# A change to a kernel

A Trainium2 kernel in Tile. Each change is traced through the code before it is run; then its result is given, and at the end why.

## The inputs

From the reference program:

~~~python
kernel_name = 'mk_xattn_ffn_d1_seqx_r4_3b9cda'
~~~

The reference program's inputs, by name, type and shape:

~~~text
x: float32 [8, 256, 512]
ctx_2048: float32 [8, 256, 512]
mask_Bx1x2048_fk1: float32 [8, 1, 512]
L0_xattn_Wq: float32 [256, 256]
L0_xattn_bq: float32 [256]
L0_xattn_Wk: float32 [256, 256]
L0_xattn_bk: float32 [256]
L0_xattn_Wv: float32 [256, 256]
L0_xattn_bv: float32 [256]
L0_ffn_router_w: float32 [8, 512]
L0_ffn_shared_gate: float32 [352, 512]
L0_ffn_shared_up: float32 [352, 512]
L0_ffn_shared_down: float32 [512, 352]
L0_ffn_w_gate: float32 [8, 352, 512]
L0_ffn_w_up: float32 [8, 352, 512]
L0_ffn_w_down: float32 [8, 512, 352]
~~~

## The kernel

This version passes the check below. Parts that the changes do not touch are left out, as marked.

~~~python
from collections import deque
from contextlib import ExitStack
import concourse.bass as bass
import concourse.tile as tile
from concourse import mybir
from concourse.masks import make_identity, make_upper_triangular
from concourse._compat import with_exitstack
F32 = mybir.dt.float32
BF16 = mybir.dt.bfloat16
I32 = mybir.dt.int32
AF = mybir.ActivationFunctionType
ALU = mybir.AluOpType
AX = mybir.AxisListType
PSUM = bass.MemoryType.PSUM
P = 128
B, C, T = 8, 256, 512
HEADS, HD = 16, 16
E, I = 8, 352
# ... lines 19 to 23 left out
NG = 4
NSTEP = 4
NB = B - 1
NS = 2 * B
ROWS = NS * P
NOWHERE = 2 * ROWS
NT = 2 * NS + E - 1
# ... lines 31 to 37 stand in the diff
    tc: tile.TileContext,
    x: bass.AP,
    src: bass.AP,
    mask: bass.AP,
    Wq: bass.AP,
    bq: bass.AP,
    Wk: bass.AP,
    bk: bass.AP,
    Wv: bass.AP,
    bv: bass.AP,
    router_w: bass.AP,
    shared_gate: bass.AP,
    shared_up: bass.AP,
    shared_down: bass.AP,
    w_gate: bass.AP,
    w_up: bass.AP,
    w_down: bass.AP,
    out: bass.AP,
):
    nc = tc.nc
    ctx.enter_context(tc.manual_schedule())
    def pool(name, bufs, **kw):
        return ctx.enter_context(tc.tile_pool(name=name, bufs=bufs, **kw))
    const = pool("const", 1)
    wts = pool("wts", 1)
    one = pool("one", 1)
    two = pool("two", 2)
    three = pool("three", 3)
# ... lines 66 to 71 stand in the diff
    ps_m = pool("ps_m", 2, space=PSUM)
    ring = deque([1, 2, 0])
    ENDING = [False]
    def bank(shape, dt, name, own=False):
        ring.rotate(-1)
        i = 0 if own else ring[-1]
        if i == 0:
            return ps_m.tile(shape, dt, tag="long", name=name, bufs=1)
        if i in (3, 4):
            return ps_s.tile(shape, dt, tag=f"s{i - 2}", name=name)
        if i == 5:
            return ps_av.tile(shape, dt, tag="av", name=name)
        return ps_m.tile(shape, dt, tag="mm", name=name)
# ... lines 85 to 98 left out
    S = {}
    def load_batch(b):
        mb = one.tile([P, T], F32, tag="mb", name=f"mb{b}")
        nc.sync.dma_start(out=mb, in_=mask[b, 0].partition_broadcast(P))
        ct = one.tile([P, 2, T], F32, tag="ctx", name=f"ctx{b}")
        nc.sync.dma_start(out=ct, in_=src[b].rearrange("(h p) t -> p h t", p=P))
        S[b].update({"mb": mb, "ctx": ct})
    def load_x(b):
        xt = three.tile([P, 2, T], F32, tag="x", name=f"x{b}")
        nc.sync.dma_start(out=xt, in_=x[b].rearrange("(h p) t -> p h t", p=P))
        S[b] = {"x": xt}
    def load_square(W, queue=nc.scalar):
        nat = five.tile([P, 2, C], F32, tag="acc", name="wnat")
        queue.dma_start(out=nat, in_=W.rearrange("(o p) c -> p o c", p=P))
        return nat
    S[0] = {
        "x": three.tile([P, 2, T], F32, tag="x", name="x0"),
        "mb": one.tile([P, T], F32, tag="mb", name="mb0"),
        "ctx": one.tile([P, 2, T], F32, tag="ctx", name="ctx0"),
    }
    mrow = three.tile([P, T], F32, tag="e", name="mrow")
    bflat = three.tile([4, P], F32, tag="e", name="bflat")
    rnat = three.tile([E, T], F32, tag="e", name="rnat")
    nc.vector.memset(mrow, 0.0)
    top = const.tile([P, P], F32, name="top")
    nc.vector.memset(top, 0.0)
    nc.vector.memset(top[:1, :], 1.0)
    for i in range(2):
        nc.sync.dma_start(out=S[0]["x"][:, i, :], in_=x[0, i * P : i * P + P, :])
# ... lines 128 to 131 left out
    for i in range(2):
        nc.sync.dma_start(out=S[0]["ctx"][:, i, :], in_=src[0, i * P : i * P + P, :])
    wv_nat = load_square(Wv, nc.sync)
    nc.sync.dma_start(out=rnat, in_=router_w)
    ident = const.tile([P, P], F32, name="ident")
    make_identity(nc, ident)
    rowis = const.tile([P, 32], F32, name="rowis")
    nc.vector.tensor_reduce(rowis, ident.rearrange("p (j r) -> p r j", j=4), AX.X, ALU.add)
    alpha = const.tile([P, 2, 2, NG // 2], F32, name="alpha")
    beta = const.tile([P, 2, 2], F32, name="beta")
    mine = const.tile([P, 2], F32, name="mine")
    mhalf = const.tile([P, 1], F32, name="mhalf")
    nc.gpsimd.memset(mhalf, -0.5)
    rank = const.tile([P, E], F32, name="rank")
    identb = const.tile([P, P], BF16, name="identb")
    before = const.tile([P, P], BF16, name="before")
    onesb = const.tile([P, P], BF16, name="onesb")
    base0 = const.tile([P, E], F32, name="base0")
# ... lines 150 to 156 stand in the diff
    HZ = []
    for i in range(2):
        HZ.append(const.tile([P, I], BF16, name=f"hz{i}"))
    bvb = const.tile([P, C], F32, name="bvb")
    NM = []
# ... lines 162 to 169 stand in the diff
    ACC = [[dram.tile([P, T], F32, name=f"accd{b}_{tt}") for tt in range(2)] for b in range(NB - 1)]
    scattered, FETCHED, LATE_ROWS = {}, [], []
    def scatter(to, rows, what, **bounds):
        i = nc.gpsimd.indirect_dma_start(
            to[:, :], bass.IndirectOffsetOnAxis(ap=rows, axis=0), what, None, **bounds
        ).ins
        for j in FETCHED if to is xs else ():
            tc.declare_no_dep(i, j, reason="these tiles hold rows of other batches alone")
        if to is xs and FETCHED:
# ... lines 179 to 185 stand in the diff
        nc.vector.memset(terms, 0.0)
        for a in range(2):
            r = HD * (1 - a)
            R0, R1, R2 = (rowis[:, r + i : r + i + 1] for i in range(3))
            nc.vector.tensor_reduce(mine[:, a : a + 1], rowis[:, HD * a : HD * a + HD], AX.X, ALU.add)
            nc.vector.tensor_scalar(beta[:, 0, a : a + 1], R0, -BIG, None, ALU.mult)
            nc.vector.tensor_add(beta[:, 1, a : a + 1], R0, R1)
            for R, big in ((R1, -BIG), (R0, BIG)):
                nc.vector.scalar_tensor_tensor(
                    terms[:, 0, a], R.to_broadcast([P, 2]), big, terms[:, 0, a], ALU.mult, ALU.add
                )
            nc.vector.tensor_sub(terms[:, 1, a], terms[:, 1, a], R1.to_broadcast([P, 2]))
            nc.vector.tensor_sub(beta[:, 1, a : a + 1], beta[:, 1, a : a + 1], R2)
    def bias_terms():
# ... lines 200 to 202 left out
        def spread_out():
            for side in range(2):
                for a in range(2):
                    nc.vector.scalar_tensor_tensor(
                        alpha[:, side, a], pt[:, side], mine[:, a : a + 1], terms[:, side, a], ALU.mult, ALU.add
# ... lines 208 to 211 left out
    WvT = wts.tile([P, 2, C], F32, name="WvT")
# ... lines 213 to 228 left out
    def weight_thunks():
        def up_rows(W, dst, ic):
            i0, n = ICH[ic]
            nat = five.tile([P, T], F32, tag="acc", name="wnat")
            nc.sync.dma_start(out=nat[:n, :], in_=W[i0 : i0 + n, :])
            def go():
                pt = ps_m.tile([P, NKC, P], F32, tag="mm", name="pt")
                for kc in range(NKC):
                    nc.tensor.transpose(pt[:, kc, :n], nat[:n, kc * P : (kc + 1) * P], ident[:n, :n])
                nc.scalar.copy(dst[:, :, i0 : i0 + n], pt[:, :, :n])
            return go
        def down_rows(W, dst, hc):
            nat = five.tile([P, I], F32, tag="acc", name="wnat")
            nc.sync.dma_start(out=nat, in_=W[hc * P : (hc + 1) * P, :])
            def go():
                pt = ps_m.tile([P, 3, P], F32, tag="mm", name="pt")
                for ic, (i0, n) in enumerate(ICH):
                    nc.tensor.transpose(pt[:n, ic, :], nat[:, i0 : i0 + n], ident)
                cols = slice(hc * P, (hc + 1) * P)
                nc.scalar.copy(dst[:, 0:2, cols], pt[:, 0:2, :])
                nc.scalar.copy(dst[: ICH[2][1], 2, cols], pt[: ICH[2][1], 2, :])
            return go
        def of(gate, up, down, gu, d):
# ... lines 252 to 256 left out
        todo = list(of(shared_gate, shared_up, shared_down, sguT, sdT))
        ahead = deque()
# ... lines 259 to 263 left out
    def expert_weights():
        flat = lambda t: t.rearrange("a c -> (a c)").rearrange("(n m) -> n m", n=16)
        def cast(e, i):
            W, to = ((w_gate, gu16[e, 0]), (w_up, gu16[e, 1]), (w_down, d16[e]))[i]
# ... lines 268 to 285 left out
    def mask_context(b, engine=nc.gpsimd):
# ... lines 287 to 300 left out
    def project_v(b, sc):
# ... lines 302 to 308 left out
        ps = ps_m.tile([P, C], F32, tag="mm", name="psv")
        def product(kc):
            multiply(ps, ct[:, kc, sc * P : (sc + 1) * P], WvT[:, kc, :], start=(kc == 0), stop=(kc == 1))
        def rows():
# ... lines 313 to 319 left out
    def whole_v(b, sc):
        product, rows = project_v(b, sc)
# ... lines 322 to 326 left out
    def extra_rows(G, side, engine, which=(0, 1)):
        b, g = divmod(G, NG)
        if True:
            for a in which:
                t = three.tile([P, T], F32, tag="extra", name=f"extra{side}_{G + a}")
                at, be = alpha[:, side, a, g // 2 : g // 2 + 1], beta[:, side, a : a + 1]
# ... lines 333 to 337 left out
    def project_qk(G, side):
        b, g = divmod(G, NG)
        W, rhs = ((WqT, S[b]["xm"]), (WkT, S[b]["ctx"]))[side]
        ps = ps_m.tile([P, T], F32, tag="mm", name="psk" if side else "psq")
# ... lines 342 to 346 left out
        def rows(a):
# ... lines 348 to 354 left out
    def row_max(G, tci, half, tag="s1", later=False):
        q, k = QK[G]
        ps = ps_s.tile([P, 2, T], F32, tag=tag, name=tag)
# ... lines 358 to 360 left out
        if G:
            c0 = 8 * half + tci
            to = NM[G % 2][:, c0 : c0 + 5 : 4]
        else:
            c0 = 64 * half + HD + 2
            to = nm_first[:, tci, c0 : c0 + 33 : 32]
# ... lines 367 to 372 left out
        ps = ps_m.tile([P, T], F32, tag="mm", name="psn")
# ... lines 374 to 376 left out
    def take_max(G):
# ... lines 378 to 380 left out
        def go():
            r = HD * (1 - G % 2) + 2
            for i in range(4):
                (nc.scalar if G == last - 1 and i % 2 else nc.sync).dma_start(
                    out=q[r : r + 97 : 32, :].rearrange("j (c i t) -> i j c t", i=4, t=32)[i],
                    in_=turned[32 * i : 32 * i + 16, :],
                )
# ... lines 388 to 390 left out
    def exp_scores(G, sc, half, tag="s2"):
# ... lines 392 to 394 left out
        ps = ps_s.tile([P, 2, T], F32, tag=tag, name="s2")
# ... lines 396 to 401 left out
        elif home == "x":
            e = three.tile([P, 2, T], F32, tag="x", name="e")
        else:
            e = two.tile([P, 4, 2, 4, 3, HD], F32, tag="V", name="e")
# ... lines 406 to 409 left out
    def attend(G, sc):
        b, g = divmod(G, NG)
        V = S[b]["V"]
        if sc == 0:
            if G < last - 1:
                AVT[G] = ps_av.tile([P, T], F32, tag="av", name="av")
            else:
                AVT[G] = bank([P, T], F32, "av", True)
        et = ET.pop((G, sc))
# ... lines 419 to 428 left out
    def turn_sums(G):
        u = one.tile([P, BLOCKS, 2, HD], F32, tag="u", name=f"u{G}")
        nc.vector.transpose(u.rearrange("p n o d -> p (n o d)"), AVT.pop(G))
        UT[G] = u
    OT = {}
    def divide(G):
        b, g = divmod(G, NG)
        c, a = divmod(g, 2)
        u = UT.pop(G)
        if a == 0:
            OT[b, c] = one.tile([P, BLOCKS, 2, HD], F32, tag="O", name=f"O{G}")
        rd = two.tile([P, BLOCKS, 1], F32, tag="rd16", name="rd")
        nc.vector.reciprocal(rd[:, :, 0], u[:, :, 1 - a, 0])
        nc.vector.tensor_mul(rd[:, :, 0], rd[:, :, 0], mturn[:, b * BLOCKS : (b + 1) * BLOCKS])
        nc.vector.tensor_mul(OT[b, c][:, :, a, :], u[:, :, a, :], rd.to_broadcast([P, BLOCKS, HD]))
    def residual(b, tt, engine=nc.gpsimd):
        s = S[b]
        acc = five.tile([P, T], F32, tag="acc", name=f"acc{b}_{tt}")
        nc.vector.transpose(acc, OT.pop((b, tt)).rearrange("p n o d -> p (n o d)"))
        engine.tensor_add(acc, acc, s["x"][:, tt, :])
        s["acc", tt] = acc
    def token_stats(b, tt):
        S[b]["tstats", tt] = norm_stats(S[b]["acc", tt])
    def token_norm(b, tt, engine=nc.gpsimd):
        s = S[b]
        acc = s["acc", tt]
        mv, rs = s.pop(("tstats", tt))
        xn = one.tile([P, T], F32, tag="rd", name="xn")
        engine.tensor_scalar(xn, acc, mv[:, 0:1], rs, ALU.subtract, ALU.mult)
        engine.tensor_add(acc, acc, xn)
        s["xn", tt] = xn
    LATE = {}
    def late(tag, n=4):
        if tag not in LATE:
            LATE[tag] = one.tile([P, n, T], BF16, tag=tag, name="late_" + tag)
        return LATE[tag]
    def turn_tokens(b, tt):
        s = S[b]
        xn = s.pop(("xn", tt))
        if tt == 0:
            s["xT"] = two.tile([P, NKC, C], F32, tag="xT", name=f"xT{b}")
        ps = bank([P, NKC, P], F32, "pst", True) if ENDING[0] else ps_m.tile([P, NKC, P], F32, tag="mm", name="pst")
        for kc in range(NKC):
            nc.tensor.transpose(ps[:, kc, :], xn[:, kc * P : (kc + 1) * P], ident)
        cols = slice(tt * P, (tt + 1) * P)
        nc.scalar.copy(s["xT"][:, :, cols], ps)
        s["xn", tt] = xn
        if b == B - 1:
# ... lines 477 to 484 stand in the diff
        rank2 = rank.rearrange("p (o e) -> p o e", o=1).to_broadcast([P, n, E])
        both = one.tile([P, 2, n, E], F32, tag=f"r{n}_hit", name="hit")
        t = {}
        def sm(nm, k=E, dt=F32):
            t[nm] = one.tile([P, n, k], dt, tag=f"r{n}_" + nm, name=nm)
            return t[nm]
        def logits():
            ps = bank([P, n, E], F32, "psr", True) if ENDING[0] else ps_m.tile([P, n, E], F32, tag="mm", name="psr")
            for i, tt in enumerate(tts):
                cols = slice(tt * P, (tt + 1) * P)
                if "logT" in S[b]:
                    nc.tensor.transpose(ps[:, i, :], S[b]["logT"][:, cols], ident[:E, :E])
                else:
                    for kc in range(NKC):
                        nc.tensor.matmul(
                            ps[:, i, :], S[b]["xT"][:, kc, cols], sguT[:, 1, kc, I:],
# ... lines 501 to 503 left out
        def largest():
            nc.vector.reduce_max(sm("m", 1)[:, :, 0], t["w"], axis=AX.X)
        def shift():
# ... lines 507 to 509 left out
        def total():
            nc.vector.reduce_sum(sm("m", 1)[:, :, 0], t["w"], axis=AX.X)
# ... lines 512 to 515 left out
        def best(i):
            nc.vector.reduce_max(sm("best", 1)[:, :, 0], t["w" if i == 0 else "left"], axis=AX.X)
        def hit(i):
            t[i] = both[:, i]
            nc.vector.tensor_tensor(t[i], t["w" if i == 0 else "left"], wide(t["best"]), ALU.is_equal)
        def ranked(i):
            nc.vector.tensor_mul(t[i], t[i], rank2)
        def first(i):
            nc.vector.reduce_max(sm("first", 1)[:, :, 0], t[i], axis=AX.X)
        def only(i):
            nc.vector.tensor_tensor(t[i], t[i], wide(t["first"]), ALU.is_equal)
        def left():
            nc.vector.scalar_tensor_tensor(sm("left"), t[0], -2.0, t["w"], ALU.mult, ALU.add)
        def of_choice(x):
            return x.rearrange("p (o t) e -> p o t e", o=1).to_broadcast([P, 2, n, E])
        def rounded():
            nc.vector.tensor_copy(sm("comb16", dt=BF16), t["w"])
        def parts():
# ... lines 534 to 550 stand in the diff
            h16 = t["h16"]
            t["ps"] = ps = bank([P, n + 1, E], F32, "psc", True) if ENDING[0] else ps_m.tile([P, n + 1, E], F32, tag="mm", name="psc")
            for i in range(n + 1):
                for j in range(min(i + 1, n)):
                    nc.tensor.matmul(
                        ps[:, i], before if i == j else onesb, h16[:, j], start=(j == 0), stop=(j == min(i, n - 1))
                    )
        def counted():
            start, ps = NEXT[0], t["ps"]
            nc.vector.tensor_tensor(
                sm("row"), ps[:, :n], start.rearrange("p (o e) -> p o e", o=1).to_broadcast([P, n, E]), ALU.add
            )
            NEXT[0] = two.tile([P, E], F32, tag="r_next", name="next")
            nc.vector.tensor_add(NEXT[0], start, ps[:, n])
        def rows():
            t["part"] = part = one.tile([P, 2, n, E], F32, tag=f"r{n}_part", name="part")
            nc.vector.tensor_mul(part, both, of_choice(t["row"]))
# ... lines 568 to 584 stand in the diff
            logits, largest, shift, total, share_of, weights, *pick(0),
            of(first, 0), of(only, 0), left, *pick(1), of(first, 1), of(only, 1),
# ... lines 587 to 596 stand in the diff
        count = SIZES[part]
        packed8, packed3 = (count + 7) // 8, (count + 2) // 3
        sm = lambda nm, n: one.tile([P] + n, F32, tag="m_" + nm, name=nm)
        t = {}
        row8 = lambda x: x.rearrange("p (o e) -> p o e", o=1)
        col = lambda x: x.rearrange("p (n o) -> p n o", o=1)
# ... lines 603 to 605 left out
        def scaled():
            nc.vector.tensor_scalar(t["n"], t["n"], 1.0 / P, -1.0 if part == 0 else 0.0, ALU.mult, ALU.add)
        def over():
            t["full"] = full = sm("wide", [E, NS])
            thr = row8(tv[:, :NS]).to_broadcast([P, E, NS])
            nc.vector.tensor_tensor(
                full, col(t["n"]).to_broadcast([P, E, NS]), thr, ALU.is_ge if part == 0 else ALU.is_gt
            )
        def tiles():
            nc.vector.reduce_sum(t["n"], t["full"], axis=AX.X)
            if part == 1:
                nc.vector.tensor_sub(t["n"], t["n"], M["done"])
        def upto_each():
            t["part"] = sm("part", [E, E])
            nc.vector.tensor_mul(t["part"], upto, row8(t["n"]).to_broadcast([P, E, E]))
        def ends():
            t["end"] = end = sm("end", [E])
            nc.vector.reduce_sum(end, t["part"], axis=AX.X)
        def shifts():
            t["shift"] = shift = sm("shift", [E])
            nc.vector.tensor_sub(shift, t["end"], t["n"])
            if part == 1:
                nc.vector.tensor_sub(shift, shift, M["done"])
            nc.vector.scalar_tensor_tensor(shift, shift, float(P), base0, ALU.mult, ALU.subtract)
        def passed():
            t["past"] = past = sm("wide", [count, E - 1])
            nc.vector.tensor_tensor(
                past, row8(t["end"][:, : E - 1]).to_broadcast([P, count, E - 1]),
                col(tv[:, :count]).to_broadcast([P, count, E - 1]), ALU.is_le,
            )
        def experts():
            e = t["e"] = sm("e", [packed8, 8])
            nc.vector.memset(e, 0.0)
            nc.vector.reduce_sum(e.rearrange("p a i -> p (a i)")[:, :count], t["past"], axis=AX.X)
        def rows():
            step = sm("step", [E - 1])
            nc.vector.tensor_sub(step, t["shift"][:, 1:], t["shift"][:, : E - 1])
            past = t["past"]
            nc.vector.tensor_mul(past, past, row8(step).to_broadcast([P, count, E - 1]))
        def row_of():
            r3 = t["r3"] = sm("r", [packed3, 3])
            nc.vector.memset(r3, 0.0)
            r = M["r", part] = r3.rearrange("p a i -> p (a i)")[:, :count]
            nc.vector.reduce_sum(r, t["past"], axis=AX.X)
# ... lines 650 to 656 stand in the diff
            p = sm("p3", [packed3])
            nc.vector.reduce_sum(p, packed, axis=AX.X)
            M["row", part] = ri = one.tile([P, packed3], I32, tag="m_ri", name="ri")
            nc.vector.tensor_copy(ri, p)
        def packed_experts():
            e = t["e"]
            nc.vector.tensor_mul(e, e, row8(eights).to_broadcast([P, packed8, 8]))
            M["e", part] = ei = one.tile([P, packed8], I32, tag="m_ei", name="ei")
            p = sm("p", [packed8])
            nc.vector.reduce_sum(p, e, axis=AX.X)
            nc.vector.tensor_copy(ei, p)
        def covered():
            M["done"] = done = sm("done", [E])
            nc.vector.tensor_scalar(t["end"], t["end"], float(SURE), None, ALU.min)
            nc.vector.tensor_copy(done, t["end"])
            nc.vector.tensor_sub(done[:, 1:], done[:, 1:], t["end"][:, : E - 1])
        return (
            [held, scaled, over, tiles, upto_each, ends, shifts, passed, experts, rows, row_of, bounded, packed_rows],
            [packed_experts] + [covered] * (part == 0),
        )
# ... lines 677 to 683 stand in the diff
                return
# ... lines 685 to 716 stand in the diff
        def numbers(what, n, engine, top):
            why = "experts and rows are bounded where they are counted"
            _, v = nc.values_load_multi_w_load_instructions(
                what[0:1, 0:n], engines=(engine,), min_val=0, max_val=top,
                skip_runtime_bounds_check_because=why,
            )
            return v
        def experts(part):
            EIGHT[part].extend(numbers(M["e", part], (SIZES[part] + 7) // 8, mybir.EngineType.PE, 8**8 - 1))
        def weights_of(t, W, n, at):
# ... lines 727 to 729 left out
            return cols[:, bass.ds(FIRST[t, per] + at, n)]
        def find(t, per):
            part, i = of_part(t)
            v, i = EIGHT[part][i // 8], i % 8
# ... lines 734 to 737 left out
        def gate_up_of(t):
            xT = XT.pop(t)
            pg = bank([P, I], F32, "eg")
            pu = bank([P, I], F32, "eu")
# ... lines 742 to 749 left out
            th = two.tile([P, I], F32, tag="th", name="eth")
            nc.scalar.activation(th, pg, AF.Tanh, scale=0.5)
            nc.vector.scalar_tensor_tensor(HZ[t % 2], th, 1.0, pu, ALU.add, ALU.mult)
            fetch(t + AHEAD)
        def turn_h(t):
            ps = bank([P, 3, P], BF16, "pht")
            for ic, (i0, n) in enumerate(ECH):
                nc.tensor.transpose(ps[:, ic, :], HZ[t % 2][:, i0 : i0 + n], identb)
            HT[t] = two.tile([P, 3, P], BF16, tag="hT", name="hT")
            evacuate(HT[t], ps)
        def down_of(t):
            ht = HT.pop(t)
# ... lines 762 to 772 stand in the diff
                if t < end:
                    todo.append((1.3, lambda t=t: gate_up_of(t)))
                if first + 2 <= t:
                    todo.append((0.7, lambda t=t: down_of(t - 2)))
# ... lines 777 to 783 stand in the diff
            [four.tile([P, T], F32, tag=tag, name="again") for tag in "qk" for _ in range(3)]
        )
        for _ in range(3):
            e = three.tile([P, 2, T], F32, tag="e", name="again2")
            room.extend(e[:, i, :] for i in range(2))
        byrow = zs.rearrange("(r c) t -> r c t", c=2)
        Z = []
        def rooms(pool, tag, n, tiles=1):
            for _ in range(tiles):
                z = pool.tile([P, n, 2, T], BF16, tag=tag, name="z_" + tag)
                Z.extend(z[:, j] for j in range(n))
        def all_rooms():
            rooms(two, "V", 3, 2)
            rooms(three, "extra", 1, 3)
            rooms(two, "xT", 2)
            rooms(three, "x", 2, 2)
# ... lines 800 to 806 stand in the diff
            nc.sync.dma_start(out=Z[n], in_=byrow[n * P : (n + 1) * P])
        def add(n):
            b, tt = halves[n]
            a = S[b]["acc", tt]
            ps = bank([P, T], F32, "pz")
# ... lines 812 to 815 left out
        n = range(NS)
        return (
            deque(lambda of=of: again(*of) for of in halves[: 2 * (NB - 1)]),
            deque(lambda i=i: results(i) for i in n), add, lambda n, c: Z[n][:, c, :],
        )
    def shared_units(b, own):
        s, t = S[b], {}
        n = ICH[2][1]
        more = E if b < B - 1 else 0
        def product(ps, m, ic, more=0):
# ... lines 826 to 832 left out
        def gate():
            th = two.tile([P, 2, C], F32, tag="th", name="th")
            nc.scalar.activation(th, t[0], AF.Tanh, scale=0.5)
            t["th"] = th
        def first(ic=slice(0, 2)):
            nc.vector.scalar_tensor_tensor(t["h"][:, ic, :], t["th"][:, ic, :], 1.0, t[1][:, ic, :], ALU.add, ALU.mult)
        def rest(m):
            if m == 0:
                t["h"] = one.tile([P, 3, C], F32, tag="hs", name="h")
                t["gu"] = bank([P, 2, C], F32, "pgu", own)
                return product(t["gu"][:n, m, :], m, 2)
            return product(t["gu"][: n + more, m, :], m, 2, more)
        def last():
            th = two.tile([P, C], F32, tag="th", name="th")
            nc.scalar.activation(th[:n, :], t["gu"][:n, 0, :], AF.Tanh, scale=0.5)
            nc.vector.scalar_tensor_tensor(t["h"][:n, 2, :], th[:n, :], 1.0, t["gu"][:n, 1, :], ALU.add, ALU.mult)
            if more:
                s["logT"] = logT = one.tile([E, C], F32, tag="logT", name="logT")
                nc.scalar.copy(logT, t["gu"][n : n + E, 1, :])
        def part(m, ic):
            if ic == 0:
                t[m] = bank([P, 2, C], F32, "pg" if m == 0 else "pu", own)
            return product(t[m][:, ic, :], m, ic)
        def fine(begin, end=None):
            todo = []
            def go(kc):
                if kc == 0:
                    todo.extend(begin())
                todo[kc]()
                if kc == NKC - 1 and end:
                    end()
            return [(0.43, lambda kc=kc: go(kc)) for kc in range(NKC)]
        def down(tt, ic, half=None):
            i0, n = ICH[ic]
            if ic == 0 and not half:
                if (b, tt) == (B - 1, 1):
                    t["y"] = ps_av.tile([P, T], F32, tag="av", name="psy")
                else:
                    t["y"] = bank([P, T], F32, "psy", b != NB - 1)
            cols = slice(None) if half is None else slice(half * T // 2, (half + 1) * T // 2)
            multiply(
                t["y"][:, cols], t["h"][:n, ic, tt * P : (tt + 1) * P], sdT[:n, ic, cols],
                start=(ic == 0), stop=(ic == 2 and b < B - 1),
            )
            if b == B - 1:
# ... lines 878 to 880 left out
            if half == 1 and (ic == 2 or ic == 1 and halfway):
                acc = s["acc", tt]
# ... lines 883 to 886 left out
                nc.vector.scalar_tensor_tensor(acc[:, cols], t["y"][:, cols], 0.5, acc[:, cols], ALU.mult, ALU.add)
                if ic == 2 and b < NB - 1:
                    nc.sync.dma_start(out=ACC[b][tt], in_=acc)
            elif ic == 2 and half is None:
                acc = s["acc", tt]
                nc.vector.scalar_tensor_tensor(acc, t["y"], 0.5, acc, ALU.mult, ALU.add)
                if b < NB - 1:
                    nc.sync.dma_start(out=ACC[b][tt], in_=acc)
        def final(tt):
            acc, y = s["acc", tt], t["y", tt]
            for c in range(2):
                nc.tensor.matmul(y, twice, own_results(2 * b + tt, c), start=False, stop=(c == 1))
            for i, queue in enumerate((nc.sync, nc.scalar)):
                cols = slice(i * T // 2, (i + 1) * T // 2)
                nc.vector.scalar_tensor_tensor(acc[:, cols], y[:, cols], 0.5, acc[:, cols], ALU.mult, ALU.add)
                queue.dma_start(out=out[b, tt * P : (tt + 1) * P, cols], in_=acc[:, cols])
# ... lines 903 to 914 left out
    last = B * NG
    LEAD = 2
    STEPS = 8 * NG
    SHARED = [
        (10, 1), (11, 3), *((n, 1) for n in range(12, 25)), (25, 2), (26, 1), *((n, 1) for n in range(29, 32)),
        *((STEPS + n, 1) for n in range(5)), (STEPS + 5, 2), (STEPS + 6, 1), (STEPS + 7, 3), (STEPS + 8, 1),
        (STEPS + 9, 1),
# ... lines 922 to 934 stand in the diff
        items = [go[1] if isinstance(go, tuple) else go for go in items]
        for n, count in at:
            while len(plan) <= n:
                plan.append([])
            for _ in range(count):
                plan[n].append(items.pop(0))
# ... lines 941 to 945 left out
    def square(nat, dst, scale, *where):
        pt = turn_square(nat, *where).rearrange("p k (c o) -> p k c o", c=2)
        if scale == 1.0:
            nc.scalar.copy(dst, pt)
        else:
            nc.scalar.mul(dst, pt, scale)
    s0 = S[0]
    s0["xm"] = one.tile([P, 2, T], F32, tag="xm", name="xm0")
    def shifted(i):
        mv, rs = s0["stats", i]
        nc.vector.scalar_tensor_tensor(
            s0["xm"][:, i, :], s0["x"][:, i, :], mv[:, 0:1], s0["mb"], ALU.subtract, ALU.mult
# ... lines 958 to 963 left out
    ps = ps_m.tile([P, T], F32, tag="mm", name="psm")
    nc.tensor.matmul(ps, top, mrow, start=True, stop=True)
# ... lines 966 to 999 left out
    for e in range(E):
        nc.gpsimd.memset(rank[:, e : e + 1], float(E - e))
    nc.gpsimd.tensor_copy(identb, ident)
    make_upper_triangular(nc, before, 1.0, diag=False)
    nc.gpsimd.memset(onesb, 1.0)
    nc.gpsimd.memset(upto, 0.0)
    for e in range(E):
        nc.gpsimd.memset(base0[:, e : e + 1], float(ROWS * e))
        nc.gpsimd.memset(upto[:, e, : e + 1], 1.0)
# ... lines 1009 to 1016 stand in the diff
    nc.sync.dma_start(out=mnat, in_=mask.rearrange("b o (c p) -> (b o c) p", p=P))
    mcol = const.tile([P, B * 4], F32, name="mcol")
    mturn = const.tile([P, B * BLOCKS], F32, name="mturn")
    mwide = two.tile([P, 4, 32], F32, tag="th", name="mwide")
    nc.sync.dma_start(
        out=mwide, in_=mask.rearrange("b o (n t) -> (b o n) t", t=32).rearrange("p (o t) -> p o t", o=1).to_broadcast([P, 4, 32])
# ... lines 1023 to 1025 left out
    for r in range(8):
        row_max(0, r // 2, r % 2, ("s1", "s2")[r % 2])
        if r % 2:
            weights.pop(0)[1]()
        else:
            busy(2 if r > 2 else 0)
        if r == 0:
            pt = ps_m.tile([P, B * 4], F32, tag="long", name="pt", bufs=1)
            nc.tensor.transpose(pt, mnat, ident[: B * 4, : B * 4])
# ... lines 1035 to 1039 left out
            nc.tensor.transpose(pt, mwide.rearrange("p j t -> p (j t)"), ident)
            nc.scalar.copy(mturn, pt)
        elif r == 5:
            turn_router()
    best = row_max(1, 0, 0, "s1", True)
    busy(2)
# ... lines 1046 to 1065 stand in the diff
        2: {6: residual, 7: token_stats, 8: token_norm, 9: turn_tokens, 10: round_tokens},
    }
    LAST_FFN = {3: residual, 5: token_stats}
    LATER, NEWV = {}, {}
    SPARE.update({(last - 2, 3, 0): "x", (last - 1, 1, 0): "x", (last - 1, 3, 0): "V"})
    V_AT = {
# ... lines 1072 to 1077 left out
    def project_pair(G):
        at = 8 * (G - 2)
        sides = {}
        def put(n, go):
            project.setdefault(at + n, []).append(go)
        def part(n, side, kc):
            def go():
                if kc == 0:
                    sides[side] = project_qk(G, side)
                sides[side][0](kc)
            put(n, go)
        def rows(n, side, a):
            put(n, lambda: sides[side][1](a))
        extra = lambda n, side: put(n, lambda: extra_rows(G, side, nc.gpsimd))
        def whole(side, places):
            for kc, n in enumerate(places[:2]):
                part(n, side, kc)
            for a, n in enumerate(places[2:]):
                rows(n, side, a)
# ... lines 1097 to 1112 left out
    for b in range(B):
        plan = later + [[] for _ in range(STEPS - len(later))]
        if b == 0:
            spread(plan, clears, [(n, 1) for n in range(8, 45) if n % 8 != 4])
            spread(plan, weights, [(11, 1), (13, 1), (15, 1), (27, 1), (29, 1), (31, 1)])
        if 1 <= b <= 4:
            for n in range(6):
                plan[5 * n + 1].append(casts.pop(0))
        if 2 <= b <= 5:
            for n in range(6):
                plan[(9, 12, 16, 20, 25, 28)[n]].append(turns.pop(0))
        if b == NB - 1:
            for n in range(4):
                plan[4 * n + 18].append(lambda n=n: nc.gpsimd.memset(dT[: 3 * P - I, 2 * n : 2 * n + 2, 2], 0.0))
        if 0 < b < B - 1:
            spread(plan, route(b - 1), ROUTE)
            units, early = shared_units(b - 1, True)
            spread(plan, units, SHARED)
            plan[28].append(early)
        elif b == B - 1:
            units, early = shared_units(b - 1, True)
# ... lines 1134 to 1149 stand in the diff
        plan = plan[:STEPS]
        for g in range(NG):
            G = NG * b + g
            for h in range(8):
                st, half = divmod(h, 2)
                short = G == 0 and h < 6
                R = 8 * (G + 1) + h + LEAD - short
                if (G or h) and R // 8 < last:
                    row_max(R // 8, (R % 8) // 2, R % 2)
                largest = take_max(G + 1) if h == 7 - LEAD and G + 1 < last and not short else None
                final = R // 8 >= last
                if not final:
                    exp_scores(G, st, half if short else 1 - half)
# ... lines 1163 to 1165 left out
                if 0 < b and 8 * g + h == (17 if b < B - 1 else 15):
                    plan[8 * g + h].pop(0)()
# ... lines 1168 to 1176 left out
                if G > 0:
# ... lines 1178 to 1182 left out
                    if b == pb == B - 1 and pg == 1:
# ... lines 1184 to 1188 left out
                    if LATER.get(8 * G + h, (0, turn_tokens))[1] is not turn_tokens:
                        LATER.pop(8 * G + h)[0]()
                n = 8 * g + h
                if b + 2 < B:
# ... lines 1193 to 1196 left out
                if b + 1 < B:
# ... lines 1198 to 1205 left out
                    elif n in V_AT:
                        for sc, kc in V_AT[n]:
# ... lines 1208 to 1211 left out
                            else:
                                NEWV.pop(sc)[1]()
# ... lines 1214 to 1219 left out
                for go in project.pop(8 * G + h, ()):
                    go()
                for go in plan[8 * g + h]:
                    go()
                if 8 * G + h in LATER:
                    LATER.pop(8 * G + h)[0]()
# ... lines 1226 to 1230 left out
    tiles, units = deque(tiles), deque(units)
    def some(todo, n):
        for _ in range(min(n, len(todo))):
            go = todo.popleft()
            (go[1] if isinstance(go, tuple) else go)()
    attend(last - 1, NSTEP - 1)
    turn_sums(last - 1)
    ring.extend([3, 4, 5])
    ENDING[0] = True
    some(units, 6)
    experts(0)
    some(tiles, 1)
# ... lines 1243 to 1263 stand in the diff
        for go in AT.get(n, ()):
            go()
        some(short, PARTS.get(n, 0))
        if again and (n < 9 or n > 20 and n % 3 == 0):
            again.popleft()()
        n += 1
    assert not short and not again
    more, final = shared_units(B - 1, False)
    nc.gpsimd.tensor_scalar(twice, identb, 2.0, None, ALU.mult)
    fill = deque(more)
    some(fill, 2)
    some(tiles, 2)
    some(fill, 2)
    some(tiles, 1)
# ... lines 1278 to 1281 left out
    for n in range(2 * NB):
# ... lines 1283 to 1285 left out
        add(n)
# ... lines 1287 to 1292 left out
_OUTS = [((B, C, T), "float32")]
def kernel(**inputs):
# ... lines 1295 to 1301 left out
    for name in _INS:
        a = _np.ascontiguousarray(inputs[name])
        arrays[f"in_{name}_dram"] = a
        args.append(nc.dram_tensor(f"in_{name}_dram", a.shape, _mybir.dt.from_np(a.dtype), kind="ExternalInput").ap())
    for i, (shape, dtype) in enumerate(_OUTS):
        dt = _mybir.dt.from_np(_np.dtype(dtype))
        args.append(nc.dram_tensor(f"out_{i}_dram", shape, dt, kind="ExternalOutput").ap())
# ... lines 1309 to 1313 left out
~~~

## The check

Each version is built for the chip and then run in the instruction-level simulator with its race detector on. The run must end, and the outputs must be finite and agree with the reference within bounds. A version can fail by a data race, a semaphore race, a deadlock, NaN or inf, wrong values, a read of memory that it has not written, or a refusal by the build. The simulator fills memory that was never written with NaN and refuses most reads of bytes that still belong to an earlier tile. Tile gives a tile its slot at its first write; tiles of one tag take their slots in the order in which the code first writes them, while other ready work may be reordered; a deadlock over slots is found when the kernel is built.

## Change 1, to the kernel above

~~~diff
--- before.py
+++ after.py
@@ -31,7 +31,7 @@
 SURE = 2 * 2 * NB - (E - 1)
 SIZES = (SURE, NT - SURE)
 STARTS = (0, SURE)
-SCALE = 2 * P
+WIDE = T + 32
 @with_exitstack
 def xattn_ffn_kernel(
     ctx: ExitStack,
@@ -66,6 +66,7 @@
     four = pool("four", 4)
     five = pool("five", 5)
     six = pool("six", 6)
+    ten = pool("ten", 10)
     dram = pool("dram", 1, space=bass.MemoryType.DRAM)
     ps_s = pool("ps_s", 1, space=PSUM)
     ps_av = pool("ps_av", 1, space=PSUM)
@@ -150,7 +151,6 @@
     upto = const.tile([P, E, E], F32, name="upto")
     eights = const.tile([P, 8], F32, name="eights")
     thirds = const.tile([P, 3], F32, name="thirds")
-    ncol = const.tile([P, 1], F32, name="ncol")
     tv = const.tile([P, max(SIZES)], F32, name="tv")
     place0 = const.tile([P, 2, 2], F32, name="place0")
     twice = const.tile([P, P], BF16, name="twice")
@@ -162,8 +162,7 @@
     for i in range(2):
         nm = const.tile([P, 32], F32, name=f"nm{i}")
         NM.append(nm)
-    xs = dram.tile([SCALE * P, T], BF16, name="xs")
-    whose = dram.tile([E * ROWS + P, 2], F32, name="whose")
+    xs = dram.tile([E * ROWS, WIDE], BF16, name="xs")
     gu16 = dram.tile([E, 2, I, T], BF16, name="gu16")
     d16 = dram.tile([E, T, I], BF16, name="d16")
     zs = dram.tile([2 * ROWS, T], BF16, name="zs")
@@ -179,7 +178,7 @@
             LATE_ROWS.append(i)
         before = scattered.setdefault(to.name, [])
         for j in before:
-            tc.declare_no_dep(i, j, reason="no row is written twice")
+            tc.declare_no_dep(i, j, reason="a row that is written twice gets the same values")
         before.append(i)
     terms = const.tile([P, 2, 2, NG // 2], F32, name="terms")
     def row_terms():
@@ -477,8 +476,11 @@
             round_tokens(b, tt, nc.vector)
     def round_tokens(b, tt, engine=nc.gpsimd):
         s = S[b]
-        s["xnb", tt] = three.tile([P, T], BF16, tag="xnb", name="xnb")
-        engine.tensor_copy(s["xnb", tt], s.pop(("xn", tt)))
+        s["xnb", tt] = xnb = four.tile([P, WIDE], BF16, tag="xnb", name="xnb")
+        engine.tensor_copy(xnb[:, :T], s.pop(("xn", tt)))
+        engine.memset(xnb[:, T + 4 :], 0.0)
+    def owner(row):
+        return row[:, T : T + 2].bitcast(I32), row[:, T + 2 : T + 4].bitcast(F32)
     def route(b, tts=(0, 1), rows_first=False):
         n = len(tts)
         wide = lambda t: t.to_broadcast([P, n, E])
@@ -534,17 +536,8 @@
             t["part"] = part = one.tile([P, 2, n, E], F32, tag=f"r{n}_part", name="part")
             nc.vector.scalar_tensor_tensor(part, both, 0.5, of_choice(t["comb16"]), ALU.mult, ALU.mult)
         def shares():
-            t["who"] = who = two.tile([P, 2, n, 2], F32, tag=f"r{n}_who", name="who")
-            nc.vector.reduce_sum(who[:, :, :, 1], t["part"], axis=AX.X)
-        def names():
-            nc.vector.tensor_scalar(
-                t["who"][:, :, :, 0], place0[:, :, tts[0] : tts[0] + n], float(2 * b * C - NOWHERE), None, ALU.add
-            )
-        def name(i, c):
-            k = tts[0] + i
-            nc.gpsimd.tensor_scalar(
-                t["who"][:, c, i, :1], place0[:, c, k : k + 1], float(2 * b * C - NOWHERE), None, ALU.add
-            )
+            t["share"] = share = two.tile([P, 2, n], F32, tag=f"r{n}_who", name="share")
+            nc.vector.reduce_sum(share, t["part"], axis=AX.X)
         def chosen():
             nc.vector.tensor_add(sm("h16", dt=BF16), t[0], t[1])
         def count():
@@ -568,17 +561,14 @@
         def place():
             t["pos"] = pos = one.tile([P, 2, n], F32, tag=f"r{n}_pos", name="pos")
             nc.vector.reduce_sum(pos, t["part"], axis=AX.X)
-        def put_rows(i, c):
-            t["at", i, c] = at = two.tile([P, 1], I32, tag=f"r{i}{c}_at", name="at")
+        def put(i, c):
+            at = two.tile([P, 1], I32, tag=f"r{i}{c}_at", name="at")
             (nc.gpsimd if rows_first else nc.vector).tensor_copy(at, t["pos"][:, c, i : i + 1])
-            scatter(xs, at, S[b]["xnb", tts[i]][:, :])
-        def put_names(i, c):
-            if rows_first:
-                name(i, c)
-            scatter(whose, t["at", i, c], t["who"][:, c, i])
-        def put(i, c):
-            put_rows(i, c)
-            put_names(i, c)
+            row, k = S[b]["xnb", tts[i]], tts[0] + i
+            name, share = owner(row)
+            nc.gpsimd.tensor_scalar(name, place0[:, c, k : k + 1], float(2 * b * C), None, ALU.add)
+            nc.gpsimd.tensor_copy(share, t["share"][:, c, i : i + 1])
+            scatter(xs, at, row[:, :])
         of = lambda f, i: lambda: f(i)
         pick = lambda i: [of(best, i), of(hit, i), of(ranked, i)]
         chain = [
@@ -587,10 +577,10 @@
         ]
         places = [count, counted, rows, place]
         names_of = [rounded, parts, shares]
-        each = lambda f: [lambda i=i, c=c: f(i, c) for i in range(n) for c in range(2)]
+        puts = [lambda i=i, c=c: put(i, c) for c in range(2) for i in range(n)]
         if rows_first:
-            return chain + [chosen] + places + each(put_rows), names_of + each(put_names)
-        return chain[:6] + [rounded] + chain[6:] + names_of[1:] + [names, chosen] + places + each(put)
+            return chain + [chosen, count] + names_of + places[1:] + puts
+        return chain[:6] + [rounded] + chain[6:] + names_of[1:] + [chosen] + places + puts
     NEXT = [base0]
     M = {}
     def expert_map(part):
@@ -650,7 +640,7 @@
         def bounded():
             r = M["r", part]
             nc.vector.scalar_tensor_tensor(r, tv[:, :count], float(P), r, ALU.mult, ALU.subtract)
-            nc.vector.tensor_scalar(r, r, t["shift"][:, :1], float(E * ROWS), ALU.subtract, ALU.min)
+            nc.vector.tensor_scalar(r, r, t["shift"][:, :1], float((E * NS - 1) * P), ALU.subtract, ALU.min)
         def packed_rows():
             packed = sm("r3", [packed3, 3])
             nc.vector.tensor_mul(packed, t["r3"], row8(thirds).to_broadcast([P, packed3, 3]))
@@ -677,7 +667,7 @@
     def expert_tiles():
         XT, HT = {}, {}
         AHEAD = 3
-        ROW, EIGHT, NAMES = ([], []), ([], []), {}
+        ROW, EIGHT, WHO = ([], []), ([], []), {}
         of_part = lambda t: (1, t - SURE) if t >= SURE else (0, t)
         def fetch(t):
             if t >= NT:
@@ -685,32 +675,20 @@
             part, i = of_part(t)
             if i == 0:
                 ROW[part].extend(
-                    numbers(M["row", part], (SIZES[part] + 2) // 3, mybir.EngineType.SP, SCALE**3 - 1)
+                    numbers(M["row", part], (SIZES[part] + 2) // 3, mybir.EngineType.SP, P**3 - 1)
                 )
             v = ROW[part][i // 3]
-            row = (v // SCALE ** (i % 3)) % SCALE * P if i % 3 else v % SCALE * P
+            row = (v // P ** (i % 3)) % P * P if i % 3 else v % P * P
             XT[t] = late("ctx")[:, t % 4, :].rearrange("p (k n) -> p k n", n=P)
-            i = nc.sync.dma_start_transpose(out=XT[t], in_=xs[bass.ds(row, P), :]).ins
-            if part == 0:
-                for j in LATE_ROWS:
-                    tc.declare_no_dep(i, j, reason="this tile holds rows of other batches alone")
-                FETCHED.append(i)
-        def whom(part):
-            rows = one.tile([P, P, 2], F32, tag="m_rows", name="rows")
-            nc.gpsimd.dma_start(out=rows, in_=whose[: P * P].rearrange("(n p) w -> n p w", p=P))
-            pick = one.tile([P, SIZES[part]], F32, tag="m_pick", name="pick")
-            nc.vector.tensor_scalar(pick, M["r", part], ncol, None, ALU.is_equal)
-            def go():
-                n = SIZES[part]
-                ps = bank([P, 2, n], F32, "pwho", True)
-                for w in range(2):
-                    nc.tensor.matmul(ps[:, w], rows[:, :, w], pick, start=True, stop=True)
-                to = one.tile([P, n], I32, tag=f"m_to{part}", name="to")
-                nc.vector.tensor_scalar(to, ps[:, 0], float(NOWHERE), None, ALU.add)
-                weight = one.tile([P, n], F32, tag=f"m_weight{part}", name="weight")
-                nc.vector.tensor_copy(weight, ps[:, 1])
-                NAMES[part] = to, weight
-            M["whom", part] = go
+            WHO[t] = ten.tile([P, 4], BF16, tag="who", name="who")
+            for i in (
+                nc.sync.dma_start_transpose(out=XT[t], in_=xs[bass.ds(row, P), :T]).ins,
+                nc.sync.dma_start(out=WHO[t], in_=xs[bass.ds(row, P), T : T + 4]).ins,
+            ):
+                if part == 0:
+                    for j in LATE_ROWS:
+                        tc.declare_no_dep(i, j, reason="this tile holds rows of other batches alone")
+                    FETCHED.append(i)
         flat = lambda W: W.rearrange("p e a b c -> p (e a b c)" if len(W.shape) == 5 else "p e a b -> p (e a b)")
         GU, DN = (2 * NKC * I, flat(guT)), (3 * T, flat(dT))
         FIRST = {}
@@ -762,11 +740,10 @@
             ps = bank([P, T], F32, "ey")
             for ic in range(3):
                 nc.tensor.matmul(ps, ht[:, ic, :], weights_of(t, DN, T, ic * T), start=(ic == 0), stop=(ic == 2))
-            part, i = of_part(t)
-            to, weight = NAMES[part]
+            who = WHO.pop(t)
             y = late("mb", 2)[:, t % 6, :] if t % 6 < 2 else late("xm")[:, t % 6 - 2, :]
-            nc.scalar.activation(y, ps, AF.Copy, scale=weight[:, i : i + 1])
-            scatter(zs, to[:, i : i + 1], y, bounds_check=2 * ROWS - 1, oob_is_err=False)
+            nc.scalar.activation(y, ps, AF.Copy, scale=who[:, 2:4].bitcast(F32))
+            scatter(zs, who[:, :2].bitcast(I32), y, bounds_check=2 * ROWS - 1, oob_is_err=False)
         def stream(first, end):
             todo = []
             for t in range(first, end + 2):
@@ -777,7 +754,7 @@
                 if first + 1 <= t <= end:
                     todo.append((0.2, lambda t=t: turn_h(t - 1)))
             return todo
-        return lambda: [fetch(t) for t in range(AHEAD)], whom, experts, stream(0, NT)
+        return lambda: [fetch(t) for t in range(AHEAD)], experts, stream(0, NT)
     def give_back():
         halves = [(b, tt) for b in range(B) for tt in range(2)][:NS]
         room = deque(
@@ -800,7 +777,7 @@
             rooms(five, "acc", 1)
         def again(b, tt):
             S[b]["acc", tt] = a = room.popleft()
-            nc.gpsimd.dma_start(out=a, in_=ACC[b][tt])
+            nc.sync.dma_start(out=a, in_=ACC[b][tt])
         def results(n):
             if not Z:
                 all_rooms()
@@ -922,13 +899,13 @@
     ]
     SOONER = [(n, 1 + n % 2 * 2) for n in range(10, 22)]
     FIRST_ROWS = [
-        (15, 2), (16, 2), (17, 1), (18, 2), (19, 2), (20, 2), (21, 3), (22, 4), (23, 8),
+        (15, 2), (16, 2), (17, 1), (18, 2), (19, 2), (20, 2), (21, 3), (22, 4), (23, 11),
     ]
     ROW_MAP = [(24, 13)]
     FETCH_AT = 24
     ROUTE = [
         (17, 1), (18, 1), (19, 1), (20, 2), (21, 1), (22, 2), (24, 2), (25, 2), (26, 1), (27, 2), (28, 1),
-        (29, 3), (31, 2), (STEPS + 1, 1), (STEPS + 9, 1), (STEPS + 10, 1), (STEPS + 11, 2),
+        (29, 3), (31, 1), (STEPS + 1, 1), (STEPS + 9, 1), (STEPS + 10, 1), (STEPS + 11, 2),
         *((STEPS + n, 1) for n in range(12, 16)),
     ]
     def spread(plan, items, at):
@@ -1009,8 +986,7 @@
     for i in range(8):
         nc.gpsimd.memset(eights[:, i : i + 1], float(8**i))
     for i in range(3):
-        nc.gpsimd.memset(thirds[:, i : i + 1], float(SCALE**i) / P)
-    nc.gpsimd.iota(ncol, [[0, 1]], channel_multiplier=P, allow_small_or_imprecise_dtypes=True)
+        nc.gpsimd.memset(thirds[:, i : i + 1], float(P**i) / P)
     nc.gpsimd.iota(tv, [[1, max(SIZES)]], channel_multiplier=0, allow_small_or_imprecise_dtypes=True)
     nc.gpsimd.iota(place0, [[1, 2], [2 * P, 2]], channel_multiplier=2, allow_small_or_imprecise_dtypes=True)
     mnat = five.tile([B * 4, P], F32, tag="acc", name="mnat")
@@ -1046,20 +1022,17 @@
     take_first_max()
     best()
     casts, turns = expert_weights()
-    blank = three.tile([P, T], BF16, tag="xnb", name="blank")
+    blank = four.tile([P, WIDE], BF16, tag="xnb", name="blank")
     nc.gpsimd.memset(blank, 0.0)
-    nobody = five.tile([P, E * NS + 1, 2], F32, tag="acc", name="nobody")
-    nc.gpsimd.memset(nobody, 0.0)
+    nc.gpsimd.memset(owner(blank)[0], NOWHERE)
     PIECES = 4
     def clear(i):
         e, part = divmod(i, PIECES)
-        r0, r1 = (NS * part // PIECES, NS * (part + 1) // PIECES + (i == E * PIECES - 1))
+        r0, r1 = NS * part // PIECES, NS * (part + 1) // PIECES
         nc.sync.dma_start(
-            out=xs[e * ROWS + r0 * P : e * ROWS + r1 * P, :].rearrange("(n p) t -> p n t", p=P),
-            in_=blank.rearrange("p (o t) -> p o t", o=1).to_broadcast([P, r1 - r0, T]),
+            out=xs[(e * NS + r0) * P : (e * NS + r1) * P, :].rearrange("(n p) t -> p n t", p=P),
+            in_=blank.rearrange("p (o t) -> p o t", o=1).to_broadcast([P, r1 - r0, WIDE]),
         )
-        if i == 0:
-            nc.sync.dma_start(out=whose.rearrange("(p n) w -> p n w", p=P), in_=nobody)
     clears = [(1.0, lambda i=i: clear(i)) for i in range(E * PIECES)]
     FFN = {
         0: {4: residual, 6: token_stats, 7: token_norm, 9: turn_tokens, 14: round_tokens},
@@ -1134,16 +1107,15 @@
             spread(plan, units[:24], SOONER)
             plan[20].append(early)
             units = units[24:]
-            first_rows, first_names = route(b - 1, rows_first=True)
+            first_rows = route(b - 1, rows_first=True)
             row_map, expert_numbers = expert_map(0)
-            fetch, whom, experts, tiles = expert_tiles()
+            fetch, experts, tiles = expert_tiles()
             spread(plan, first_rows, FIRST_ROWS)
             spread(plan, row_map, ROW_MAP)
-            plan[FETCH_AT] += first_names[:3] + expert_numbers + [fetch] + first_names[3:]
+            plan[FETCH_AT] += expert_numbers + [fetch]
             plan[22] += [lambda: ring.remove(0)]
             plan[22] += [go for _, go in units[:2]]
             units = units[2:]
-            plan[28] += [lambda: whom(0)]
             plan[29] += [lambda: divide(last - 2)]
             plan[26] += [lambda: token_norm(b, 0, nc.vector)]
         later = plan[STEPS:]
@@ -1243,21 +1215,18 @@
     divide(last - 1)
     some(tiles, 2)
     some(units, len(units))
-    M["whom", 0]()
     again, results, add, own_results = give_back()
     AT = {
         2: [lambda: turn_tokens(B - 1, 0), lambda: residual(B - 1, 1, nc.vector)],
         3: [lambda: token_stats(B - 1, 1)],
         4: [lambda: token_norm(B - 1, 1, nc.vector)],
         5: [lambda: turn_tokens(B - 1, 1)],
-        16: [lambda: whom(1)],
         20: [lambda: experts(1)],
-        22: [lambda: M["whom", 1]()],
     }
-    rows, names = route(B - 1, rows_first=True)
+    rows = route(B - 1, rows_first=True)
     row_map, expert_numbers = expert_map(1)
-    short = deque(rows + row_map + expert_numbers + names)
-    PARTS = {6: 1, 7: 6, 8: 6, 9: 5, 10: 1, 11: 7, 12: 5, 13: 5, 14: 7, 15: 4}
+    short = deque(rows + row_map + expert_numbers)
+    PARTS = {6: 1, 7: 6, 8: 6, 9: 5, 10: 4, 11: 5, 12: 6, 13: 5, 14: 5}
     n = 2
     while len(tiles) > 3:
         some(tiles, 3)
~~~

### Trace

1. The hunks, in order.
   - Constants: `SCALE` goes, `WIDE = T + 32` = 544.
   - Pool `ten` (10 slots) is added. `ncol` and the DRAM tile `whose` go. `xs` becomes [E*ROWS, WIDE] = [16384, 544].
   - `scatter`: only a reason string changes.
   - `round_tokens`: `xnb` becomes [P, 544] in pool `four`. `owner` gives an I32 view at columns 512:514 and an F32 view at 514:516.
   - `route`: `names`, `name` and `put_names` go, `share` is [P,2,n], `put` is merged, and the lists are reordered.
   - `bounded`: the clamp is now (E*NS-1)*P. Packing uses base P.
   - `fetch`: a second DMA fills `WHO[t]`. `whom` goes.
   - `down_of` takes scale and offsets from `WHO`.
   - `again` moves to the sync queue.
   - `FIRST_ROWS`, `ROUTE` and `PARTS` are recounted.
   - `thirds`, `blank` and `clear` are adapted, `nobody` goes, and the call sites follow.

2. Are all 544 columns of a scattered row written? `tensor_copy(xnb[:, :T], ...)` covers 0..511 and `memset(xnb[:, T + 4 :], 0.0)` covers 516..543. In `put`, `tensor_scalar(name, ...)` writes 512..513 and `tensor_copy(share, ...)` writes 514..515, both before `scatter(xs, at, row[:, :])`. The views start at bytes 1024 and 1028 and the row pitch is 1088 bytes, all multiples of 4. Every column is written.

3. The same `xnb` is rewritten for c=1 after the c=0 scatter has read it. `declare_no_dep` is applied only between scatters, and between scatters to `xs` and `FETCHED`. The tracked write-after-read from scatter to `tensor_scalar` stands, so c=1 waits for the c=0 DMA. For n=2 the order is (c0,i0),(c0,i1),(c1,i0),(c1,i1).

4. Are the names right? `place0` holds 2p + c + 256k, and adding `float(2 * b * C)` = 512b gives 2(256b+128k+p)+c. The largest is 3584+256+254+1 = 4095, exact in fp32 and inside `bounds_check=2 * ROWS - 1` = 4095. The blank name is NOWHERE = 4096, which is dropped. The old form subtracted NOWHERE and added it back, giving the same number.

5. Could the share's bits, read as bf16, be a NaN pattern? `parts` multiplies the bf16 `comb16` by 0.5 and a one-hot mask, then `shares` sums. The low half of the fp32 is zero and the high half is an ordinary value of a finite share. The name's halves are 0 and at most 4096, tiny positive patterns. No cast takes place in the DMA, since both sides are BF16. No NaN arises.

6. Row packing. The clamp is 127*128 = 16256, so row/P is at most 127 and fits base 128. Three digits stay below 2^21, exact in fp32. `v % P * P` and `(v // P ** (i % 3)) % P * P` return a row of at most 16256, and row+128 = 16384 ends exactly at the end of `xs`. `thirds` holds P**i / P to match.

7. Unused tiles formerly landed on a blank block at row 16384 that no longer exists. Where now? For t past the last end, `past` counts 7 experts, so the row is 14336 + 128j, clamped to 16256. Those rows lie in expert 7's region beyond its rows and still hold `blank` with name 4096, so their output is dropped. If expert 7 had more than 1920 rows, the clamped tile would repeat a real tile under the same expert, and the same values would be written twice. Part 0 has SURE = 28-7 = 21 guaranteed full tiles and needs no blank.

8. Are all rows of `xs` cleared first? `clear(i)` covers (e*16 + r0)*128 with r0 = 0,4,8,12, so 32 calls cover 16384 rows. Steps 8..44 without n%8==4 give 37-5 = 32 places. Each writes all 544 columns from `blank`, whose name is set after the zero fill.

9. List lengths. `chain` has 6+3+3+3+2 = 17 items.
   - rows_first: 17+2+3+3+4 = 29. `FIRST_ROWS` sums to 18+11 = 29.
   - Ordinary: 17+3+1+4+4 = 29. `ROUTE` sums to 16 through step 28, +3 = 19, +1 = 20, +1+1+1+2 = 25, +4 = 29.
   - Tail: 29+13+1 = 43. `PARTS` is 1+6+6+5+4+5+6+5+5 = 43.
   `assert not short` is met.

10. In rows_first, `count` now precedes three vector items before `counted`. Can the held PSUM tile deadlock? In batch 7 all 11 items run at step 23 together, with no foreign bank between. In the tail `count` is in n=10 and `counted` is first in n=11, as in the old split. Its tile is `own`, tag "long", and `ring.remove(0)` keeps the stream's `eg`, `eu`, `pht` and `ey` off it. No printed own allocation falls between. `parts` and `rows` share tag `r2_part`, but `shares` reads the first before `rows` takes the slot.

11. `xnb` slots. The order is blank, b0t0, b0t1, b1t0, b1t1, b2t0. Tile k now waits for tile k-4 instead of k-3. The later freeing of tt=0 costs one put place (STEPS+12 and 13 become 12 and 14), while the tile that reuses it is one later. b1t1 reuses `blank`, whose readers end at step 44. With batch b's rounding leading its puts, b2t0 waits for b0t0's puts, a looser demand than the former b1t1 on b0t0.

12. `WHO` slots. `gate_up_of(t)` calls `fetch(t+3)`, and `down_of(t-2)` follows it. The live tiles are t-2..t+3, six of ten. The scatter and the ScalarE scale read the tile through tracked views. `who[:, :2].bitcast(I32)` is a [P,1] offset and `who[:, 2:4].bitcast(F32)` a [P,1] scale, from bytes 0 and 4. No slot cycle.

13. Does the new read of names race with batch 7's scatters? Both fetch DMAs get no_dep with `LATE_ROWS` only for part 0. Part-0 tiles are full of rows of batches 0..6, whose puts (step 23) precede `fetch` (step 24) and keep their dependency. Later rows lie beyond full tiles, so bytes are disjoint. Part 1 starts with `fetch(21)` in `gate_up_of(18)` at n=18. Batch 7's puts end at n=12 and `M["row", 1]` is built by n=14, and their dependency on `xs` is kept. No race.

14. The transpose source is now `xs[..., :T]` with a 1088-byte pitch. The Trainium skill's DMA page asks for a 2-byte dtype, partitions in multiples of 16, a 32-byte-aligned SBUF side and issue from SP or ACT. It gives a speed, not a ban, for non-contiguous sources. 128 rows of 512 bf16 satisfy this, and 1088 = 34*32. The only transposing stream stays on sync. A stricter rule of the builder on the source pitch is not visible.

15. `again` on sync: `ACC` was stored by sync DMAs whose completion is tracked. The rooms reuse q, k and e slots whose users were issued before the loop. Calls at n=2..8 and at 21,24,27,30,33 make 12. No fetch is needed to free a room, so the SP queue does not wait on itself. `whom` goes with both its uses, so no wait is orphaned.

16. Space: `xnb` grows by 4352-3072 = 1280 bytes and `who` by a small amount, against 1024 for `m_rows` plus `m_pick`, `m_to`, `m_weight` and `ncol`. The growth is a few hundred bytes.

17. No fault was met. The riskiest new access is the `WHO` read beside unordered late scatters, closed by the full-tile argument and by the `part == 0` guard. What remains are the builder's acceptance of the strided transpose source and of the bitcast views. The forecast is that the version passes.

Verdict before the run: it passes the check (chance of passing: 82 in 100).

### Result

The version passed the check. It also gave the right result on a Trainium2 chip.

## Why change 1 passed

A near version deadlocked:

~~~text
DeadlockException: Deadlock detected!
Tile xnb_2078 (needed by I-2079, InstTensorCopy from kernel.py::480) is waiting for a slot of tag 'xnb' (without tag= or offset=, a tile's tag is its name) of pool 'three' (bufs=3); all of that tag's slots are held by xnb_1353, xnb_1624, xnb_958.
Tile s1_2225 (needed by I-2226, InstMatmult from kernel.py::359) is waiting for a slot of tag 's1' (without tag= or offset=, a tile's tag is its name) of pool 'ps_s' (bufs=1); all of that tag's slots are held by s1_2202.
If the tiles on a line above must be live at the same time, raise bufs= for their tag or give some of them another tag.
  line 1278, in kernel: with _tile.TileContext(nc) as tc:
~~~

From that version to this one:

~~~diff
--- before.py
+++ after.py
@@ -477,5 +477,5 @@
     def round_tokens(b, tt, engine=nc.gpsimd):
         s = S[b]
-        s["xnb", tt] = xnb = three.tile([P, WIDE], BF16, tag="xnb", name="xnb")
+        s["xnb", tt] = xnb = four.tile([P, WIDE], BF16, tag="xnb", name="xnb")
         engine.tensor_copy(xnb[:, :T], s.pop(("xn", tt)))
         engine.memset(xnb[:, T + 4 :], 0.0)
@@ -1023,5 +1023,5 @@
     best()
     casts, turns = expert_weights()
-    blank = three.tile([P, WIDE], BF16, tag="xnb", name="blank")
+    blank = four.tile([P, WIDE], BF16, tag="xnb", name="blank")
     nc.gpsimd.memset(blank, 0.0)
     nc.gpsimd.memset(owner(blank)[0], NOWHERE)
~~~

The place most easily broken is the reuse of `xnb` slots. `puts` now runs c outside i, so the last scatter reading tile tt=0 is the third put. `ROUTE` ends in `*((STEPS + n, 1) for n in range(12, 16))`, which moves that read from STEPS+13 to STEPS+14.

The near version differs only in allocating both `xnb` tiles from pool `three`. Its build stopped with xnb_2078, needed by the `tensor_copy` of `round_tokens`, waiting while xnb_958, xnb_1353 and xnb_1624 held the slots.

Likely the holders are b0t0, b0t1 and b1t0, and the waiter is b1t1. The line `14: round_tokens`, likely tt=1 in the next batch, falls on that same step, and `LATER` entries other than `turn_tokens` run ahead of `plan`. The copy then needs b0t0's slot before the code reaches b0t0's last put. The message's second line shows `s1` stuck as well.

In the kernel before the change, three slots sufficed because i was outside and tt=0 was finished at STEPS+13. Here `four.tile([P, WIDE]` gives b1t1 the slot of `blank`, and b2t0 is the first to need b0t0's.

The deciding rule, from the message, the statement of the check and the kernel's `tc.manual_schedule()`: a tile needs a free slot at its first write, in code order, and where each engine issues in the order written, a slot that only a later instruction on the same engine frees never comes free.

The trace in hindsight. The forecast was right. Step 11 decided it: it found the move "12 and 13 become 12 and 14" and the added slot, though not that three slots would fail, likely because `14: round_tokens` meets that step.

Step 11 is false in "whose readers end at step 44": `n % 8 != 4` leaves out 44, so the last clear is at 43. Step 7 is false in "Unused tiles formerly landed on a blank block at row 16384": the old code also gave them row 14336 + 128j, and only those with j of 16 or more were clamped to 16384. Step 16 is false in "The growth is a few hundred bytes": `m_pick`, the two `m_to`, the two `m_weight` and `ncol` take 400 bytes beside the 1024 of `m_rows`, against 1280 for `xnb` and 80 for `who`. With each tile padded to 32 bytes, the growth is 1600 - 1536 = 64 bytes. These other counts hold: 32 clears, 29 and 29 route items, 43 tail items, 12 calls of `again`.

The pass settles the build's acceptance of the transpose source of pitch 1088 bytes and of the bitcast views. The given chip result settles that they work there. The places of `round_tokens` rest partly on left-out lines.

To carry over. When a change reorders the readers of a rotating tile, find the step of each tile's last read and of the first write that reuses its slot, and compare their order within that step. Count the slots from that.
